# A change to a kernel

A Trainium2 kernel in raw Bass. Each change is traced through the code before it is run; then its result is given, and at the end why.

## The inputs

From the reference program:

~~~python
kernel_name = 'mk_macaron_d1_jaxref_r8_c119d0'
~~~

The reference program's inputs, by name, type and shape:

~~~text
L0_attn_hidden_states: float32 [4, 512, 256]
L0_attn_wq_a: float32 [256, 64]
L0_attn_q_a_norm_w: float32 [64]
L0_attn_wq_b: float32 [64, 2048]
L0_attn_wkv_a: float32 [256, 128]
L0_attn_kv_a_norm_w: float32 [64]
L0_attn_wkv_b: float32 [64, 2048]
L0_attn_wo: float32 [1024, 256]
L0_ffn_gate_kernel: float32 [256, 8]
L0_ffn_w0_kernel: float32 [8, 256, 512]
L0_ffn_w1_kernel: float32 [8, 256, 512]
L0_ffn_wo_kernel: float32 [8, 512, 256]
~~~

## The kernel

This version passes the check below. Parts that the changes do not touch are left out, as marked.

~~~python
import math
from contextlib import ExitStack
import numpy as np
import concourse.bass as bass
from concourse import mybir
F32 = mybir.dt.float32
F32R = mybir.dt.float32r
I32 = mybir.dt.int32
U32 = mybir.dt.uint32
ALU = mybir.AluOpType
ACT = mybir.ActivationFunctionType
AX = mybir.AxisListType
P = 128
B, S, D = 4, 512, 256
T = B * S
NT = T // P
GT = S // P
NG = NT // GT
KC = D // P
E, TOPK, MLP = 8, 2, 512
# ... lines 21 to 24 left out
ROW = D + 2
SKIP = 1 << 20
WEXP = 2 * KC * MLP + MC * D
WPIECE = WEXP // 3
NH, HD, ROPE = 16, 64, 64
HALF = ROPE // 2
PAIRS = NH // 2
# ... lines 32 to 39 stand in the diff
    extra, inter = 1.0 / base ** ex, 1.0 / (factor * base ** ex)
    corr = lambda rot: ROPE * math.log(orig / (rot * 2 * math.pi)) / (2 * math.log(base))
    low, high = max(math.floor(corr(fast)), 0), min(math.ceil(corr(slow)), ROPE - 1)
    if low == high:
        high = high + 0.001
    ramp = np.clip((np.arange(HALF, dtype=np.float64) - low) / (high - low), 0.0, 1.0)
    freq = inter * ramp + extra * (1.0 - ramp)
    ang = np.outer(np.arange(S, dtype=np.float64), freq)
# ... lines 48 to 77 left out
class Steps:
    def __init__(self, eng, sem):
        self.eng, self.sem, self.done = eng, sem, 0
    def step(self, ins):
        ins.then_inc(self.sem, 1)
        self.done += 1
    def settle(self):
        self.eng.wait_ge(self.sem, self.done)
def build(nc, x_in, wq_a, qn_w, wq_b, wkv_a, kvn_w, wkv_b, wo, gate, w0, w1, wout, const, ids_in, out):
# ... lines 87 to 91 left out
    with ctx:
        def sb(name, shape, dt=F32):
            return ctx.enter_context(nc.sbuf_tensor(name, shape, dt))
        def sem(name):
            return ctx.enter_context(nc.semaphore(name))
        def sems(name, n):
            return [sem(f"{name}{k}") for k in range(n)]
        bank = [ctx.enter_context(nc.psum_tensor(f"bank{k}", [P, 512], F32)) for k in range(8)]
        wraw = sb("expert_weights", [P, 2, WEXP])
        whi = sb("expert_weights_high", [P, 2 * WEXP], F32R)
        wlo = sb("expert_weights_low", [P, 2 * WEXP], F32R)
        parts = sb("split_rows_and_inner", [P, 2 * (3 * D + MLP)], F32R)
# ... lines 104 to 113 left out
        zrow = sb("empty_rows", [P, ROW])
# ... lines 115 to 117 left out
        split = nc.alloc_sbuf_tensor_at("shared_split", [P, F32R_SHARED], F32R, offset=shared_at + 4 * F32_SHARED)
        used = [0]
# ... lines 120 to 128 left out
        def area(at, shape, parts=P):
            n = int(np.prod(shape))
            v = shared[0:parts, at:at + n]
            names = "abcd"[:len(shape)]
            return v.rearrange(f"p ({' '.join(names)}) -> p {' '.join(names)}", **dict(zip(names, shape)))
        def split_area(t, at, shape):
            n = int(np.prod(shape))
            names = "abcd"[:len(shape)]
            return t[:, at:at + n].rearrange(f"p ({' '.join(names)}) -> p {' '.join(names)}", **dict(zip(names, shape)))
# ... lines 138 to 184 left out
        psum = [tiny([8]) for _ in range(2)]
        pinv = [tiny([8]) for _ in range(2)]
        xgroup = [area(u * GT * D, [GT, D]) for u in range(2)]
        xall = area(0, [NT, D])
        o = NT * D
        stage_q = area(o, [NH * 2 * HD])
        stage_kv = area(o + 2048, [NH * 2 * HD], HD)
        stage_o = area(o + 4096, [NH, D], HD)
        qnT = area(o + 8192, [NH, HD], HD)
        knT = area(o + 9216, [NH, HD], HD)
        vT = area(o + 10240, [NH, HD], HD)
        o = 2 * GT * D
        ge_tab = area(o, [TILES, E])
        o = 2 * GT * D
        xslot = [area(o + k * ROW, [ROW]) for k in range(3)]
        o += 3 * ROW + 2
        gated = area(o, [MLP])
        inter = area(o + MLP, [MLP])
# ... lines 203 to 209 stand in the diff
        psq = area(m + 1792, [GT, 3 * HD])
        keys = area(m + 2560, [GT, 3 * HD])
        cqn = area(m + 3328, [GT, P])
# ... lines 213 to 230 stand in the diff
        attl = [late[:, 0:PAIRS * S].rearrange("p (a n) -> p a n", a=PAIRS), area(F32_SHARED, [PAIRS, S])]
        x2group = [late[:, PAIRS * S + k * GT * D:PAIRS * S + (k + 1) * GT * D].rearrange("p (a n) -> p a n", a=GT)
                   for k in range(2)]
        xTr = [wvo[:, 0:KC * S // D, :].rearrange("p a n -> p (a n)").rearrange("p (c n) -> p c n", c=KC),
               area(F32_SHARED + PAIRS * S, [KC, S])]
        const_in, x_in_sem = sem("const_in"), sems("x_group_in", NG)
        attw_in, xd_copied = sem("attw_in"), sem("xd_copied")
        zrow_ready = sem("zrow_ready")
        own_v, own_a = sem("own_v"), sem("own_a")
# ... lines 240 to 258 left out
        added = [sems(f"added{f}_", 3) for f in range(2)]
        scaled_w, fold_psum, wt_sb = sem("scaled_w"), sem("fold_psum"), sem("wt_sb")
# ... lines 261 to 275 stand in the diff
        attl_in = sems("attl_in", 2)
        wo_psum, x2_ready, out_stored = sem("wo_psum"), sem("x2_ready"), sems("out_stored", 2)
        block = ctx.enter_context(nc.Block())
        def expert_steps(eng, step):
# ... lines 280 to 282 left out
            with eng.Fori(1, TILES // 3 - 1) as i:
# ... lines 284 to 287 left out
        def head_pairs(eng, pair):
            for p in range(4):
                pair(p, p % 2)
            with eng.Fori(0, (NPAIR - 6) // 2) as i:
                for v in range(2):
                    pair(i * 2 + 4 + v, v)
            for p in (NPAIR - 2, NPAIR - 1):
# ... lines 295 to 300 stand in the diff
            return isinstance(i, int) and 3 * i + k == TILES - 1
        @block.sync
        def _(sp):
# ... lines 304 to 317 left out
            def load_expert(f, e):
                to = wraw[:, bass.ds(e % 2, 1), :].rearrange("p a n -> p (a n)")
                for at, w, chunks, n in ((0, w0, KC, MLP), (KC * MLP, w1, KC, MLP), (2 * KC * MLP, wout, MC, D)):
                    sp.dma_start(to[:, at:at + chunks * n].rearrange("p (c n) -> p c n", c=chunks),
                                 w[bass.ds(e, 1)].rearrange("a (c p) n -> p (a c) n", p=P)).then_inc(w_in[f], 16)
# ... lines 323 to 326 left out
            for k in range(SPARE):
                at = E * REGION + k * P
                sp.dma_start(xs[at:at + P, :], zrow[:, :]).then_inc(tails_zeroed[0], 16)
            def moe(f):
                sp.wait_ge(tables_ready[f], 1)
                for e in range(E):
                    n = sp.value_load(cnt_i[0:1, e:e + 1], min_val=0, max_val=T)
                    sp.dma_start(xs[bass.ds(n + e * REGION, P), :], zrow[:, :]).then_inc(tails_zeroed[f], 16)
# ... lines 335 to 338 left out
                def load_rows(t, v, again):
# ... lines 340 to 342 left out
                    sp.dma_start(xslot[v], xs[bass.ds(at, P), :]).then_inc(slots_in[f][v], 16)
# ... lines 344 to 368 left out
            def store(p, par, ready):
                at = sp.snap(p * P) if not isinstance(p, int) else p * P
                sp.wait_ge(att_ready, ready)
                sp.dma_start(atd[bass.ds(at, P), :], att[par]).then_inc(att_stored[par], 16)
            def spread(p, par):
                at = p if isinstance(p, int) else sp.snap(p)
                sp.wait_ge(invT_sb, p + 1)
                sp.dma_start(invd[bass.ds(at, 1), :].rearrange("a (k q) -> (a k) q", k=8), invT).then_inc(inv_stored, 16)
                sp.wait_ge(inv_stored, (p + 1) * 16)
                for hh in range(2):
                    sp.dma_start(inv[par][hh * HD:(hh + 1) * HD], invd[bass.ds(at, 1), hh * S:(hh + 1) * S].to_broadcast([HD, S])).then_inc(inv_in[par], 16)
# ... lines 380 to 385 left out
            with sp.Fori(0, NPAIR // 2 - 2) as i:
                turn(i)
            def load_x(g):
# ... lines 389 to 391 left out
                sp.dma_start(x2group[g % 2], xd[g * S:(g + 1) * S, :]
                             .rearrange("(t p) d -> p t d", p=P)).then_inc(x_in_sem[g % 2], 16)
            def load_attended(g):
                if g > 1:
                    sp.wait_ge(wo_psum, (g - 1) * GT)
                for v in range(2):
                    sp.wait_ge(att_stored[v], 16 * (g + 1) * PAIRS // 2)
                sp.dma_start(attl[g % 2], atd[g * PAIRS * P:(g + 1) * PAIRS * P, :]
                             .rearrange("(a p) s -> p a s", p=P)).then_inc(attl_in[g % 2], 16)
            load_x(0)
# ... lines 402 to 408 stand in the diff
            for g in range(NG):
                sp.wait_ge(x2_ready, g * GT + GT)
# ... lines 411 to 421 left out
        def _(pool):
            nc.gpsimd.memset(zrow[:, 0:D + 1], 0.0).then_inc(zrow_ready, 1)
            nc.gpsimd.memset(zrow[:, D + 1:ROW].bitcast(I32), SKIP).then_inc(zrow_ready, 1)
            def root(n, at, count):
                nc.gpsimd.tensor_tensor(rstd[:, bass.ds(at, count)], veps[:, bass.ds(at, count)],
# ... lines 427 to 436 left out
            def add_results(f, dst):
                def turn(i):
                    for v in range(3):
# ... lines 440 to 443 left out
                        nc.gpsimd.indirect_dma_start(
                            out=dst, out_offset=bass.IndirectOffsetOnAxis(
                                ap=tag[v][:, 1:2].bitcast(U32), axis=0),
                            in_=ysb[v], in_offset=None, bounds_check=T - 1, oob_is_err=False,
                            compute_op=ALU.add).then_inc(added[f][v], 16)
# ... lines 449 to 454 left out
                root(0, g * GT, GT)
            for g in range(NG):
# ... lines 457 to 478 stand in the diff
                pool.wait_ge(ropeB_sb, p + 1)
                nc.gpsimd.tensor_tensor(rope, ropeA, ropeB, ALU.add).then_inc(rope_ready, 1)
            def rope_lower(p, par):
                for hh in range(2):
                    rows_ = slice(hh * HD, (hh + 1) * HD)
                    pool.wait_ge(rope_high, p * 2 + hh + 1)
                    if hh == 1:
                        pool.wait_ge(rope_low, p * 2 + 1)
# ... lines 487 to 510 stand in the diff
            for g in range(NG):
                pool.wait_ge(var2_ready, g + 1)
                nc.gpsimd.tensor_tensor(rrms, rvar, minus_half[:, 0:GT * 3].rearrange("p (a b) -> p a b", a=GT),
                                        ALU.pow).then_inc(rms_ready, 1)
                if g + 2 < NG:
# ... lines 516 to 529 stand in the diff
                last = among(p, NPAIR - 1)
                if not last:
                    rope_sum(p + 1)
# ... lines 533 to 545 stand in the diff
                for v in range(2):
                    pair(i * 2 + 4 + v, v, i + 2)
# ... lines 548 to 554 stand in the diff
            for g in range(NG):
# ... lines 556 to 565 left out
        def _(act):
            own = Steps(act, own_a)
            def copy_rows(f, g):
                act.wait_ge(xn_ready[2 * f], g + 1)
                nc.scalar.copy(rows[g % 3][:, :, 1, 0:D], rows[g % 3][:, :, 0, 0:D]).then_inc(xn_copied[f], 1)
            def xt_out(n, g, dst, freed):
                act.wait_ge(xn_psum[n], g * 2 + 1)
                act.wait_ge(freed, g)
                nc.scalar.copy(dst[:, 0, :], bank[0][:, :]).then_inc(xn_sb0[n], 1)
# ... lines 575 to 577 left out
            def fold_out(k, b, dst):
                for half in range(2):
                    act.wait_ge(fold_psum, 2 * k + half + 1)
                    nc.scalar.copy(dst[:, half * 8:half * 8 + 8, :].rearrange("p h n -> p (h n)"),
                                   bank[b + half][0:HD, :]).then_inc(wt_sb, 1)
# ... lines 583 to 608 left out
            for k in range(2):
                act.wait_ge(fold_psum, 6 + k + 1)
                src = bank[6 + k][:, :].rearrange("p (a h n) -> p a h n", a=4, h=2)
# ... lines 612 to 615 left out
            for k in range(4):
                act.wait_ge(fold_psum, 8 + k + 1)
                nc.scalar.copy(wvo[:, 2 * k:2 * k + 2, :].rearrange("p a n -> p (a n)"), bank[k][:, :]).then_inc(folded_w, 1)
                split_high(0, (2 + k) // 3, (2 + k) % 3)
            def moe(f):
                def xt_high(t, v):
                    act.wait_ge(xt_psum[f], t + 1)
                    nc.scalar.copy(xTh[:, v, :, :].rearrange("p c n -> p (c n)"), bank[0][:, 0:D]).then_inc(xth_sb[f], 1)
                def it_high(t):
                    act.wait_ge(it_psum[f], t + 1)
                    nc.scalar.copy(interTh[:, :, :].rearrange("p c n -> p (c n)"), bank[6][:, :]).then_inc(ith_sb[f], 1)
# ... lines 627 to 645 left out
                for e in range(0 if f == 0 else 2):
                    act.wait_ge(w_in[f], 48 * 2)
                    for piece in range(3):
                        split_high(f, e, piece)
# ... lines 650 to 654 left out
            for g in range(NG):
                act.wait_ge(proj_psum, g + 1)
                act.wait_ge(keys_ready, g)
                nc.scalar.copy(proj[:, 0:2, :].rearrange("p t n -> p (t n)"), bank[2][:, 0:6 * HD]).then_inc(proj_sb, 1)
# ... lines 659 to 661 left out
                nc.scalar.copy(kEh[:, g, :], bank[4][:, :]).then_inc(k_high, 1)
# ... lines 663 to 680 stand in the diff
                nc.scalar.copy(qh[par][hh][rows_], bank[7][rows_, :]).then_inc(qz_high, 1)
            def queries_rope(p, par, hh):
# ... lines 683 to 694 stand in the diff
                nc.scalar.copy(invT, bank[7][0:8, 0:P]).then_inc(invT_sb, 1)
            def pair(p, par):
# ... lines 697 to 709 stand in the diff
                        queries_rope(p + 1, 1 - par, k - 3)
                    if k == 5 and not first:
# ... lines 712 to 714 left out
            for hh in range(2):
# ... lines 716 to 722 stand in the diff
                xt_out(2, g, xTr[1], logits_psum[1])
# ... lines 724 to 726 left out
        def _(dve):
            own = Steps(dve, own_v)
            V = nc.vector
            def ln_stats(x, at, tiles, signal):
# ... lines 731 to 733 left out
                for j in range(tiles):
                    own.step(V.bn_aggr(mv[:, bass.ds(at + j, 1), :].rearrange("p a b -> p (a b)"), stats[:, j, :]))
                own.settle()
                ins = V.tensor_scalar(veps[:, bass.ds(at, tiles)],
                                      mv[:, bass.ds(at, tiles), 1:2].rearrange("p a b -> p (a b)"),
                                      LN_EPS, None, ALU.add)
# ... lines 740 to 755 left out
            def choose(f, g):
# ... lines 757 to 768 left out
                V.tensor_tensor(diff.unsqueeze(2), top[:, :, 1:2], top[:, :, 0:1], ALU.subtract).then_inc(diff_ready[f], 1)
# ... lines 770 to 774 left out
                V.tensor_tensor(mask, hot1, hot2, ALU.add).then_inc(mask_ready[f], 1)
# ... lines 776 to 786 left out
            def find_slots(f, g):
# ... lines 788 to 793 left out
                V.tensor_tensor(carry, carry, msum, ALU.add).then_inc(carry_ready[f], 1)
# ... lines 795 to 846 left out
            def split_low(f, e, piece):
                par = e % 2
                dve.wait_ge(whi_ready[f], e * 3 + piece + 1)
                V.tensor_tensor(wlo[:, bass.ds(par * WEXP + piece * WPIECE, WPIECE)],
                                wraw[:, bass.ds(par, 1), piece * WPIECE:(piece + 1) * WPIECE].rearrange("p a n -> p (a n)"),
                                whi[:, bass.ds(par * WEXP + piece * WPIECE, WPIECE)].bitcast(F32),
                                ALU.subtract).then_inc(wlo_ready[f], 1)
            def moe(f):
                def xt_low(t, v):
                    dve.wait_ge(xth_sb[f], t + 1)
                    V.tensor_tensor(xTl[:, v, :, :].rearrange("p c n -> p (c n)"), bank[0][:, 0:D],
                                    xTh[:, v, :, :].rearrange("p c n -> p (c n)").bitcast(F32), ALU.subtract).then_inc(xt_sb[f], 1)
                def it_low(t):
                    dve.wait_ge(ith_sb[f], t + 1)
                    V.tensor_tensor(interTl[:, :, :].rearrange("p c n -> p (c n)"), bank[6][:, :],
                                    interTh[:, :, :].rearrange("p c n -> p (c n)").bitcast(F32), ALU.subtract).then_inc(it_sb[f], 1)
# ... lines 863 to 926 left out
            for two in range(2):
                src = q_rope_w[:, :, :, HD + two:2 * HD:2]
# ... lines 929 to 941 left out
            def squares(g):
# ... lines 943 to 948 left out
                own.step(V.tensor_reduce(ssq, psq.rearrange("p t (a n) -> p t a n", a=3), AX.X, ALU.add))
                own.settle()
                V.tensor_scalar(rvar, ssq, 1.0 / HD, RMS_EPS, ALU.mult, ALU.add).then_inc(var2_ready, 1)
            def make_keys(g):
                x1, x2 = proj[:, :, HD:2 * HD:2], proj[:, :, HD + 1:2 * HD:2]
                own.step(V.tensor_tensor(rt[0], x1, kcos, ALU.mult))
                own.step(V.tensor_tensor(rt[1], x2, ksin, ALU.mult))
# ... lines 956 to 962 stand in the diff
                dve.wait_ge(rms_ready, g + 1)
                r_kv = rrms[:, :, 0:1].to_broadcast([P, GT, HD])
                for k in range(2):
                    own.step(V.tensor_tensor(cqn[:, :, k * HD:(k + 1) * HD], proj[:, :, 2 * HD:3 * HD],
                                             rrms[:, :, 2:3].to_broadcast([P, GT, HD]), ALU.mult))
                V.tensor_tensor(keys[:, :, HD:2 * HD], proj[:, :, 0:HD], r_kv, ALU.mult).then_inc(keys_ready, 1)
            def lower_keys(g):
                for high, low, b in ((kEh, kEl, 4), (kOh, kOl, 5)):
                    dve.wait_ge(k_high, g * 3 + b - 3)
                    V.tensor_tensor(low[:, g, :], bank[b][:, :], high[:, g, :].bitcast(F32), ALU.subtract)
                dve.wait_ge(k_high, g * 3 + 3)
                V.tensor_tensor(cq[HD:P, g, :], bank[6][HD:P, :], cq[HD:P, g, :].bitcast(F32),
                                ALU.subtract).then_inc(k_low, 1)
# ... lines 976 to 989 left out
            def ropes(p, which):
                if which == 0:
                    dve.wait_ge(qa_psum, p + 1)
                    if not among(p, 0):
# ... lines 994 to 998 left out
            def latent_lower(p, par, hh):
                rows_ = (slice(HD, P), slice(0, HD))[hh]
# ... lines 1001 to 1027 stand in the diff
                        ropes(p + 1, k - 1 if first else 1)
                    if k in (3, 4) and not last and not first:
                        latent_lower(p + 1, 1 - par, k - 3)
                    if k == 4 and not first:
# ... lines 1032 to 1050 stand in the diff
                if g >= 0:
                    if part == 0:
                        xt_out(2, g, xTr[1])
                    elif part == 1:
                        choose(1, g)
                    elif part == 2:
                        find_slots(1, g)
            for g in range(NG):
                x = x2group[g % 2]
                dve.wait_ge(x_in_sem[g % 2], (g // 2 + 4) * 16)
                for j in range(GT):
                    t = g * GT + j
                    dve.wait_ge(wo_psum, t + 1)
                    V.tensor_tensor(x[:, j, :], x[:, j, :], bank[5 + j % 2][:, 0:D], ALU.add).then_inc(x2_ready, 1)
# ... lines 1065 to 1075 left out
        def _(pe):
            mm, tr = nc.tensor.matmul, nc.tensor.transpose
# ... lines 1078 to 1092 left out
            def ranks(f, g):
# ... lines 1094 to 1100 left out
                mm(bank[3][:, 0:GT * E].rearrange("p (t e) -> p t e", e=E), ones,
                   carry.unsqueeze(1).to_broadcast([P, GT, E]), start=False, stop=True).then_inc(ranks_psum[f], 1)
            def counts(f):
                pe.wait_ge(carry_ready[f], NG)
                mm(bank[3][:, 0:E], ones, carry, start=True, stop=True).then_inc(counts_psum[f], 1)
            def moe(f):
# ... lines 1107 to 1121 left out
                def hidden(t, v, at, part, between):
# ... lines 1123 to 1128 left out
                    for c in range(KC):
                        high, low = xTh[:, v, c, :], xTl[:, v, c, :]
# ... lines 1131 to 1231 left out
            def project(g):
# ... lines 1233 to 1235 left out
                for j in range(GT):
                    for c in range(KC):
                        last = mm(bank[2 + j // 2][:, (j % 2) * 3 * HD:(j % 2 + 1) * 3 * HD],
                                  xnT[:, c, j * P:(j + 1) * P], wproj[:, c, :], start=(c == 0), stop=(c == KC - 1))
                last.then_inc(proj_psum, 1)
            def transpose_keys(g):
                pe.wait_ge(keys_ready, g + 1)
                pe.wait_ge(k_low, g)
                for j in range(GT):
                    tr(bank[4][:, j * P:(j + 1) * P], keys[:, j, 0:P], ident)
                    tr(bank[5][:, j * P:(j + 1) * P], keys[:, j, HD:HD + P], ident)
# ... lines 1247 to 1251 left out
            for g in range(NG):
                if g + 1 < NG:
                    project(g + 1)
                transpose_keys(g)
                if g + 2 < NG:
# ... lines 1257 to 1263 stand in the diff
                    if not among(p, 0):
                        pe.wait_ge(qz_low, p * 2)
                    if not among(p, 0, 1, 2):
# ... lines 1267 to 1277 stand in the diff
                high, low = (flat(t[:, bass.ds(p // PAIRS, 1), :]) for t in ((kEh, kOh)[hh], (kEl, kOl)[hh]))
                q_high, q_low = (t[par][hh][:, qt * P:(qt + 1) * P] for t in (qh, ql))
                mm(bank[k % 4][:, :], q_high, high, start=True, stop=False)
                mm(bank[k % 4][:, :], q_high, low, start=False, stop=False)
                mm(bank[k % 4][:, :], q_low, high, start=False, stop=True).then_inc(s_psum, 1)
# ... lines 1283 to 1307 stand in the diff
                tr(bank[7][0:8, 0:P], pinv[par], ident).then_inc(invT_psum, 1)
            def pair(p, par):
                first, last = among(p, 0), among(p, NPAIR - 1)
                for k in range(8):
                    transposed(p, k, first)
                    if k < 6:
                        scores(p, par, k + 2)
# ... lines 1315 to 1346 stand in the diff
                        xn_transpose(2, g)
                    elif part == 1:
                        logits(1, g)
                    elif part == 2:
                        ranks(1, g)
            for g in range(NG):
                pe.wait_ge(attl_in[g % 2], g // 2 * 16 + 16)
# ... lines 1354 to 1361 stand in the diff
                                  start=(a == 0), stop=(a == PAIRS - 1))
                    last.then_inc(wo_psum, 1)
                    second_route(g - 1, j)
            for part in range(3):
                second_route(NG - 1, part)
# ... lines 1367 to 1383 left out
~~~

## The check

Each version is built for the chip and then run in the instruction-level simulator with its race detector on. The run must end, and the outputs must be finite and agree with the reference within bounds. A version can fail by a data race, a semaphore race, a deadlock, NaN or inf, wrong values, a read of memory that it has not written, or a refusal by the build. The simulator fills memory that was never written with NaN and refuses most reads of bytes that still belong to an earlier tile. The race detector takes semaphore waits and drains, with what follows from them, as order. Queue order serves between TensorE's matmuls and transposes, except in the row-tile case below; on another engine it does not order a compute instruction's write after an earlier compute instruction's read, whatever the distance. It also counts as data races, when nothing orders them, two engines on one PSUM bank and 32-partition quadrant, reads included; two matmuls from different row tiles of one tiling mode into one bank and quadrant; and two Pool instructions in which different Q7 cores both read or both write the same 16 partitions, the cores being counted from each operand's start partition. A wait on an engine's compute instruction covers its earlier compute instructions. Most reads of SBUF or PSUM bytes last written under another tensor's name are refused, padding included.

## Change 1, to the kernel above

~~~diff
--- before.py
+++ after.py
@@ -32,8 +32,10 @@
 SCALE = (HD + ROPE) ** -0.5
 NPAIR = B * PAIRS
 LN_EPS, RMS_EPS = 1e-5, 1e-6
-F32_SHARED = 13 * S + P
-F32R_SHARED = 4 * GT * 3 * HD + 8 * S + 2 * GT * 2 * P + 2 * 3 * P
+F32_SHARED = 11 * S + P
+PT_WORDS = 2 * 2 * GT * 2 * P
+F32R_SHARED = 8 * S + PT_WORDS + (B + 2) * GT * HD + 4 * 3 * P
+BY_ACT, BY_DVE = (0, 1, 4, 7), (2, 3, 5, 6)
 def rope_tables():
     base, factor, fast, slow, orig, mscale = 10000.0, 40.0, 32.0, 1.0, 512, 0.707
     ex = np.arange(0, ROPE, 2, dtype=np.float64) / ROPE
@@ -203,7 +205,6 @@
         ysb = [area(o + 2 * MLP + k * D, [D]) for k in range(3)]
         kEh, kOh, cq = (split_area(whi, k * B * S, [B, S]) for k in range(3))
         kEl, kOl = (split_area(wlo, k * B * S, [B, S]) for k in range(2))
-        vh, vl = (split_area(wlo, 2 * B * S + k * B * GT * HD, [B, GT, HD]) for k in range(2))
         m = F32_SHARED
         xnT = area(m, [KC, S])
         proj = area(m + 1024, [GT, 3 * HD])
@@ -213,18 +214,19 @@
         rt = [area(m + 3840 + k * GT * HALF, [GT, HALF]) for k in range(4)]
         prob = [area(k * S, [S]) for k in range(2)]
         ropeA, ropeB, rope = (area((2 + k) * S, [S]) for k in range(3))
-        raw, rawl, inv, att = ([area((5 + 2 * n + k) * S, [S]) for k in range(2)] for n in range(4))
-        invT = area(13 * S, [P], 8)
+        raw, inv, att = ([area((5 + 2 * n + k) * S, [S]) for k in range(2)] for n in range(3))
+        invT = area(11 * S, [P], 8)
         o = 0
         qh, ql = ([[split_area(split, o + (4 * k + 2 * par + hh) * S, [S]) for hh in range(2)] for par in range(2)]
                   for k in range(2))
         o += 8 * S
-        pTh = [split_area(split, o + k * GT * 2 * P, [GT, 2 * P]) for k in range(2)]
-        pTl = [split_area(parts, k * GT * 2 * P, [GT, 2 * P]) for k in range(2)]
-        o += 2 * GT * 2 * P
-        vcur = [split_area(split, o + par * 2 * GT * 3 * HD, [2, GT, 3 * HD]) for par in range(2)]
-        o += 4 * GT * 3 * HD
-        wch, wcl = (split_area(split, o + k * 3 * P, [3, P]) for k in range(2))
+        pT = [[area(F32_SHARED + o + (half * 2 + hh) * GT * 2 * P, [GT, 2 * P]) for hh in range(2)] for half in range(2)]
+        o += PT_WORDS
+        values = area(F32_SHARED + o, [B, GT, HD])
+        o += B * GT * HD
+        vcur = [area(F32_SHARED + o + par * GT * HD, [GT, HD]) for par in range(2)]
+        o += 2 * GT * HD
+        wch, wcl = ([split_area(split, o + (2 * k + par) * 3 * P, [3, P]) for par in range(2)] for k in range(2))
         xTh, xTl = (split_area(parts, k * 3 * D, [3, KC, P]) for k in range(2))
         interTh, interTl = (split_area(parts, 6 * D + k * MLP, [MC, P]) for k in range(2))
         late = wraw[:, :, :].rearrange("p a n -> p (a n)")
@@ -261,15 +263,14 @@
         folded_w, wa_ready = sem("folded_w"), sem("wa_ready")
         proj_psum, proj_sb, var2_ready, rms_ready = sem("proj_psum"), sem("proj_sb"), sem("var2_ready"), sem("rms_ready")
         keys_ready, kT_psum = sem("keys_ready"), sem("kT_psum")
-        k_high, k_low, v_split = sem("keys_high"), sem("keys_low"), sem("values_split")
+        k_high, k_low, v_kept = sem("keys_high"), sem("keys_low"), sem("values_kept")
         wc_high, wc_low_due, wcur_ready = (sem(f"query_weights_{k}") for k in ("high", "low_due", "ready"))
         qa_psum, qb_psum, qz_psum = sem("qa_psum"), sem("qb_psum"), sem("qz_psum")
         ropeA_sb, ropeB_sb, rope_ready = sem("ropeA_sb"), sem("ropeB_sb"), sem("rope_ready")
         qz_high, qz_low, rope_high, rope_low = sem("qz_high"), sem("qz_low"), sem("rope_high"), sem("rope_low")
-        vcur_ready = sem("values_ready")
         s_psum, max_ready, exp_ready = sem("s_psum"), sem("max_ready"), sem("exp_ready")
-        pT_psum, pT_high, pT_low = sem("pT_psum"), sem("pT_high"), sem("pT_low")
-        o_psum, raw_sb, rawl_sb, raw_added = sem("o_psum"), sem("raw_sb"), sem("raw_low_sb"), sem("raw_added")
+        pT_psum, pT_by_act, pT_by_dve = sem("pT_psum"), sem("pT_by_act"), sem("pT_by_dve")
+        o_psum, raw_sb, vcur_ready = sem("o_psum"), sem("raw_sb"), sem("values_ready")
         pinv_ready, invT_psum, invT_sb, inv_stored = sem("pinv_ready"), sem("invT_psum"), sem("invT_sb"), sem("inv_stored")
         inv_in = sems("inv_in", 2)
         att_ready, att_stored = sem("att_ready"), sems("att_stored", 2)
@@ -295,6 +296,13 @@
                 pair(p, p % 2)
         def among(p, *these):
             return isinstance(p, int) and p in these
+        def tile(k):
+            return k % 2, k // 2
+        def wait_pT(eng, p, k):
+            if k in BY_ACT:
+                eng.wait_ge(pT_by_act, p * len(BY_ACT) + BY_ACT.index(k) + 1)
+            else:
+                eng.wait_ge(pT_by_dve, p * len(BY_DVE) + BY_DVE.index(k) + 1)
         def is_first(i, k):
             return isinstance(i, int) and (i, k) == (0, 0)
         def is_last(i, k):
@@ -402,7 +410,7 @@
             load_attended(0)
             load_x(1)
             turn(NPAIR // 2 - 2)
-            sp.wait_ge(o_psum, NPAIR * 4)
+            sp.wait_ge(o_psum, NPAIR * 2)
             load_attended(1)
             for v in range(2):
                 store(NPAIR - 2 + v, v, NPAIR - 1 + v)
@@ -457,22 +465,19 @@
                 scatter(0, g)
             pool.wait_ge(xd_copied, 16)
             add_results(0, xd)
-            def load_weights(p, used):
+            def load_weights(p, par, used):
                 a = p % PAIRS if isinstance(p, int) else pool.snap(p % PAIRS)
                 src = wpair[:, bass.ds(a, 1), :, :].rearrange("p a s n -> p (a s) n")
                 if used is not None:
                     pool.wait_ge(qz_psum, used)
-                nc.gpsimd.tensor_copy(wch, src).then_inc(wc_high, 1)
+                nc.gpsimd.tensor_copy(wch[par], src).then_inc(wc_high, 1)
                 pool.wait_ge(wc_high, p + 1)
                 pool.sem_inc(wc_low_due, 1)
-                nc.gpsimd.tensor_tensor(wcl, src, wch.bitcast(F32), ALU.subtract).then_inc(wcur_ready, 1)
+                nc.gpsimd.tensor_tensor(wcl[par], src, wch[par].bitcast(F32), ALU.subtract).then_inc(wcur_ready, 1)
             def load_values(p, par, used):
                 if used is not None:
                     pool.wait_ge(o_psum, used)
-                high, low = (src[:, bass.ds(p // PAIRS, 1), :, :] for src in (vh, vl))
-                nc.gpsimd.tensor_copy(vcur[par][:, :, :, HD:2 * HD], high.to_broadcast([P, 2, GT, HD]))
-                nc.gpsimd.tensor_copy(vcur[par][:, 0, :, :].rearrange("p t (n c) -> p t n c", n=3)[:, :, 0:3:2, :],
-                                      low.rearrange("p a t n -> p t a n").to_broadcast([P, GT, 2, HD])).then_inc(vcur_ready, 1)
+                nc.gpsimd.tensor_copy(vcur[par].unsqueeze(1), values[:, bass.ds(p // PAIRS, 1), :, :]).then_inc(vcur_ready, 1)
             def rope_sum(p):
                 if not among(p, 0):
                     pool.wait_ge(rope_low, p * 2)
@@ -487,24 +492,15 @@
                     nc.gpsimd.tensor_tensor(ql[par][hh][rows_], rope[rows_], qh[par][hh][rows_].bitcast(F32),
                                             ALU.subtract).then_inc(rope_low, 1)
                 pool.wait_ge(rope_low, p * 2 + 2)
-            def add_lower(p, par):
-                pool.wait_ge(raw_sb, p * 2 + 2)
-                pool.wait_ge(rawl_sb, p * 2 + 2)
-                nc.gpsimd.tensor_tensor(raw[par], raw[par], rawl[par], ALU.add).then_inc(raw_added, 1)
             def multiply(p, par, fills, stored):
                 if stored is not None:
                     pool.wait_ge(att_stored[par], stored)
                 pool.wait_ge(inv_in[par], fills * 32)
-                pool.wait_ge(raw_added, p + 1)
+                pool.wait_ge(raw_sb, p + 1)
                 nc.gpsimd.tensor_tensor(att[par], raw[par], inv[par], ALU.mult).then_inc(att_ready, 1)
             pool.wait_ge(folded_w, 2)
             pool.wait_ge(wa_ready, 1)
-            for par in range(2):
-                for at in (0, 2 * HD):
-                    last = nc.gpsimd.tensor_copy(vcur[par][:, 1, :, at:at + HD],
-                                                 zrow[:, 0:HD].unsqueeze(1).to_broadcast([P, GT, HD]))
-            last.then_inc(v_split, 1)
-            load_weights(0, None)
+            load_weights(0, 0, None)
             for g in range(2):
                 pool.wait_ge(veps_ready[1], g + 1)
                 root(1, 0, GT)
@@ -516,14 +512,10 @@
                     pool.wait_ge(veps_ready[1], g + 3)
                     root(1, 0, GT)
                 pool.wait_ge(keys_ready, g + 1)
-                nc.gpsimd.tensor_copy(vh[:, g, :, :], keys[:, :, HD:2 * HD]).then_inc(v_split, 1)
-                pool.wait_ge(v_split, g * 2 + 2)
-                nc.gpsimd.tensor_tensor(vl[:, g, :, :], keys[:, :, HD:2 * HD], vh[:, g, :, :].bitcast(F32),
-                                        ALU.subtract).then_inc(v_split, 1)
-                if g == 0:
-                    pool.wait_ge(v_split, 3)
-                    load_values(0, 0, None)
-            load_weights(1, 1)
+                nc.gpsimd.tensor_copy(values[:, g, :, :], keys[:, :, HD:2 * HD]).then_inc(v_kept, 1)
+            pool.wait_ge(v_kept, B)
+            load_values(0, 0, None)
+            load_weights(1, 1, None)
             rope_sum(0)
             rope_lower(0, 0)
             def pair(p, par, half):
@@ -533,13 +525,10 @@
                 if not among(p, 0, 1):
                     multiply(p - 2, par, half, None if among(p, 2, 3) else (half - 1) * 16)
                 if not among(p, NPAIR - 2, NPAIR - 1):
-                    load_weights(p + 2, p + 2)
+                    load_weights(p + 2, par, p + 1)
                 if not last:
                     rope_lower(p + 1, 1 - par)
-                if not among(p, 0):
-                    add_lower(p - 1, 1 - par)
-                if not last:
-                    load_values(p + 1, 1 - par, None if among(p, 0) else p * 4)
+                    load_values(p + 1, 1 - par, None if among(p, 0) else p * 2)
             for p in range(4):
                 pair(p, p % 2, p // 2)
             with pool.Fori(0, (NPAIR - 6) // 2) as i:
@@ -548,7 +537,6 @@
             for p in (NPAIR - 2, NPAIR - 1):
                 pair(p, p % 2, p // 2)
             multiply(NPAIR - 2, 0, NPAIR // 2, (NPAIR // 2 - 1) * 16)
-            add_lower(NPAIR - 1, 1)
             multiply(NPAIR - 1, 1, NPAIR // 2, (NPAIR // 2 - 1) * 16)
             pool.wait_ge(veps_ready[2], 1)
             root(2, 0, GT)
@@ -663,18 +651,21 @@
                 nc.scalar.copy(kOh[:, g, :], bank[5][:, :]).then_inc(k_high, 1)
                 nc.scalar.copy(cq[:, g, :], bank[6][:, :]).then_inc(k_high, 1)
             def exp(s, k, par, first):
+                hh, qt = tile(k % 8)
                 act.wait_ge(max_ready, s + 1)
                 if not first:
                     act.wait_ge(pT_psum, s - 1)
                 nc.scalar.activation(prob[k % 2], bank[k % 4][:, :], ACT.Exp,
                                      bias=negmax[:, k % 8:k % 8 + 1],
-                                     accum_out=psum[par][:, k % 8:k % 8 + 1]).then_inc(exp_ready, 1)
-            def high_probs(p, k, first):
+                                     accum_out=psum[par][:, hh * GT + qt:hh * GT + qt + 1]).then_inc(exp_ready, 1)
+            def copy_pT(p, k, first):
+                hh, qt = tile(k)
+                half = qt // 2
                 act.wait_ge(pT_psum, p * 8 + k + 1)
-                if k % 2 == 0 and not (first and k < 4):
-                    act.wait_ge(o_psum, p * 4 + k // 2 - 1)
-                nc.scalar.copy(pTh[k // 2 % 2][:, :, (k % 2) * P:(k % 2 + 1) * P],
-                               bank[4 + k % 2][:, :].rearrange("p (c n) -> p c n", c=GT)).then_inc(pT_high, 1)
+                if k in (BY_ACT[0], BY_ACT[2]) and not first:
+                    act.wait_ge(o_psum, p * 2 + half - 1)
+                nc.scalar.copy(pT[half][hh][:, :, (qt % 2) * P:(qt % 2 + 1) * P],
+                               bank[4 + k % 2][:, :].rearrange("p (c n) -> p c n", c=GT)).then_inc(pT_by_act, 1)
             def queries_latent(p, par, hh):
                 act.wait_ge(qz_psum, p + 1)
                 rows_ = (slice(HD, P), slice(0, HD))[hh]
@@ -683,12 +674,6 @@
                 act.wait_ge(rope_ready, p + 1)
                 rows_ = (slice(0, HD), slice(HD, P))[hh]
                 nc.scalar.copy(qh[par][hh][rows_], rope[rows_]).then_inc(rope_high, 1)
-            def take_output(p, par, hh):
-                rows_ = slice(hh * HD, (hh + 1) * HD)
-                act.wait_ge(o_psum, p * 4 + hh * 2 + 2)
-                if hh == 0 and not among(p, 0, 1):
-                    act.wait_ge(att_ready, p - 1)
-                nc.scalar.copy(raw[par][rows_], bank[6][rows_, :]).then_inc(raw_sb, 1)
             def take_inverse(p):
                 act.wait_ge(invT_psum, p + 1)
                 act.wait_ge(inv_stored, p * 16)
@@ -697,13 +682,10 @@
                 first, last = among(p, 0), among(p, NPAIR - 1)
                 for k in range(8):
                     s = p * 8 + k
-                    if k == 2 and not first:
-                        take_output(p - 1, 1 - par, 1)
-                    if k == 6:
-                        take_output(p, par, 0)
                     if not (last and k == 7):
                         exp(s + 1, k + 1, par if k < 7 else 1 - par, first and k < 1)
-                    high_probs(p, k, first)
+                    if k in BY_ACT:
+                        copy_pT(p, k, first)
                     if k in ((3, 4) if first else (2, 3)) and not last:
                         queries_latent(p + 1, 1 - par, k - (3 if first else 2))
                     if k in (3, 4) and not last:
@@ -716,7 +698,6 @@
                 queries_rope(0, 0, hh)
             exp(0, 0, 0, True)
             head_pairs(act, pair)
-            take_output(NPAIR - 1, 1, 1)
             take_inverse(NPAIR - 1)
             for g in range(NG):
                 copy_rows(1, g)
@@ -956,7 +937,7 @@
                 own.step(V.tensor_tensor(rt[2], x2, kcos, ALU.mult))
                 own.step(V.tensor_tensor(rt[3], x1, ksin, ALU.mult))
                 own.settle()
-                dve.wait_ge(v_split, g * 2 + 1)
+                dve.wait_ge(v_kept, g)
                 for at in (0, 2 * HD):
                     own.step(V.tensor_tensor(keys[:, :, at:at + HALF], rt[0], rt[1], ALU.subtract))
                     own.step(V.tensor_tensor(keys[:, :, at + HALF:at + HD], rt[2], rt[3], ALU.add))
@@ -1001,27 +982,27 @@
                 dve.wait_ge(qz_high, p * 2 + 1 + hh)
                 V.tensor_tensor(ql[par][hh][rows_], bank[7][rows_, :], qh[par][hh][rows_].bitcast(F32),
                                 ALU.subtract).then_inc(qz_low, 1)
-            def take_output(p, par, hh):
-                rows_, low_rows = slice(hh * HD, (hh + 1) * HD), slice((1 - hh) * HD, (2 - hh) * HD)
-                dve.wait_ge(o_psum, p * 4 + hh * 2 + 2)
-                if hh == 0 and not among(p, 0, 1):
+            def take_output(p, par):
+                dve.wait_ge(o_psum, p * 2 + 2)
+                if not among(p, 0, 1):
                     dve.wait_ge(att_ready, p - 1)
-                V.tensor_copy(rawl[par][rows_], bank[6][low_rows, :]).then_inc(rawl_sb, 1)
-            def low_probs(p, k):
-                dve.wait_ge(pT_high, p * 8 + k + 1)
-                at = slice((k % 2) * P, (k % 2 + 1) * P)
-                V.tensor_tensor(pTl[k // 2 % 2][:, :, at], bank[4 + k % 2][:, :].rearrange("p (c n) -> p c n", c=GT),
-                                pTh[k // 2 % 2][:, :, at].bitcast(F32), ALU.subtract).then_inc(pT_low, 1)
+                V.tensor_copy(raw[par], bank[6][:, :]).then_inc(raw_sb, 1)
+            def copy_pT(p, k, first):
+                hh, qt = tile(k)
+                half = qt // 2
+                dve.wait_ge(pT_psum, p * 8 + k + 1)
+                if k in (BY_DVE[0], BY_DVE[2]) and not first:
+                    dve.wait_ge(o_psum, p * 2 + half - 1)
+                V.tensor_copy(pT[half][hh][:, :, (qt % 2) * P:(qt % 2 + 1) * P],
+                              bank[4 + k % 2][:, :].rearrange("p (c n) -> p c n", c=GT)).then_inc(pT_by_dve, 1)
             def invert_sums(p, par):
                 dve.wait_ge(exp_ready, p * 8 + 8)
                 V.reciprocal(pinv[par], psum[par]).then_inc(pinv_ready, 1)
             def pair(p, par):
                 first, last = among(p, 0), among(p, NPAIR - 1)
                 for k in range(8):
-                    if k == 2 and not first:
-                        take_output(p - 1, 1 - par, 1)
-                    if k == 6:
-                        take_output(p, par, 0)
+                    if k == 4 and not first:
+                        take_output(p - 1, 1 - par)
                     if k == 7 and not among(p, NPAIR - 2, NPAIR - 1):
                         ropes(p + 2, 0)
                     if k in ((1, 2) if first else (1,)) and not last:
@@ -1032,19 +1013,20 @@
                         invert_sums(p - 1, 1 - par)
                     if not (last and k >= 6):
                         row_max(p * 8 + k + 2, k + 2)
-                    low_probs(p, k)
+                    if k in BY_DVE:
+                        copy_pT(p, k, first)
                     if k in (3, 4) and first:
                         latent_lower(p + 1, 1 - par, k - 3)
             ropes(0, 0)
             ropes(0, 1)
-            dve.wait_ge(v_split, B * 2 + 1)
+            dve.wait_ge(v_kept, B)
             latent_lower(0, 0, 0)
             latent_lower(0, 0, 1)
             row_max(0, 0)
             row_max(1, 1)
             head_pairs(dve, pair)
             invert_sums(NPAIR - 1, 1)
-            take_output(NPAIR - 1, 1, 1)
+            take_output(NPAIR - 1, 1)
             own.step(V.memset(carry, 0.0))
             own.settle()
             def second_route(g, part):
@@ -1257,7 +1239,7 @@
                     xn_transpose(1, g + 2)
             def flat(v):
                 return v.rearrange("p a n -> p (a n)")
-            def queries(p, part):
+            def queries(p, par, part):
                 src = flat(cq[:, bass.ds(p // PAIRS, 1), :])
                 if part == 0:
                     pe.wait_ge(wcur_ready, p + 1)
@@ -1267,11 +1249,11 @@
                         pe.wait_ge(invT_sb, p - 2)
                 else:
                     pe.wait_ge((ropeA_sb, ropeB_sb)[part - 1], p + 1)
-                mm(bank[7][:, :], wch[:, part, :], src, start=True, stop=False)
-                mm(bank[7][:, :], wcl[:, part, :], src, start=False, stop=True)\
+                mm(bank[7][:, :], wch[par][:, part, :], src, start=True, stop=False)
+                mm(bank[7][:, :], wcl[par][:, part, :], src, start=False, stop=True)\
                     .then_inc((qa_psum, qb_psum, qz_psum)[part], 1)
             def scores(p, par, k):
-                hh, qt = k // 4, k % 4
+                hh, qt = tile(k)
                 if k == 0:
                     pe.wait_ge(rope_low, p * 2 + 2)
                     pe.wait_ge(qz_low, p * 2 + 2)
@@ -1283,25 +1265,26 @@
             def transposed(p, k, first):
                 s = p * 8 + k
                 pe.wait_ge(exp_ready, s + 1)
-                if not (first and k < 2):
-                    pe.wait_ge(pT_low, s - 1)
+                if k > 1:
+                    wait_pT(pe, p, k - 2)
+                elif not first:
+                    wait_pT(pe, p - 1, k + 6)
                 for c in range(GT):
                     last = tr(bank[4 + k % 2][:, c * P:(c + 1) * P], prob[k % 2][:, c * P:(c + 1) * P], ident)
                 last.then_inc(pT_psum, 1)
-            def attend(p, par, half, piece, first=False):
-                hh, at = half // 2, slice((half % 2) * 2 * P, (half % 2 + 1) * 2 * P)
-                if piece == 0:
+            def attend(p, par, half, c, first=False):
+                at = slice(half * 2 * P, (half + 1) * 2 * P)
+                if c == 0:
                     if half == 0:
                         pe.wait_ge(vcur_ready, p + 1)
-                    pe.wait_ge(pT_low, p * 8 + half * 2 + 2)
-                    if half % 2 == 0 and not (first and half == 0):
-                        pe.wait_ge(raw_sb, p * 2 + hh)
-                        pe.wait_ge(rawl_sb, p * 2 + hh)
-                cols = slice((1 - hh) * HD, (1 - hh) * HD + P)
-                for c in (2 * piece, 2 * piece + 1):
-                    mm(bank[6][:, at], vcur[par][:, 0, c, cols], pTh[half % 2][:, c, :], start=(c == 0), stop=False)
-                    last = mm(bank[6][:, at], vcur[par][:, 1, c, cols], pTl[half % 2][:, c, :], start=False, stop=(c == GT - 1))
-                if piece == 1:
+                    for n in (0, 1):
+                        wait_pT(pe, p, (BY_ACT, BY_DVE)[n][half * 2 + 1])
+                    if half == 0 and not first:
+                        pe.wait_ge(raw_sb, p)
+                for hh in range(2):
+                    last = mm(bank[6][hh * HD:(hh + 1) * HD, at],
+                              vcur[par][:, c, :], pT[half][hh][:, c, :], start=(c == 0), stop=(c == GT - 1))
+                if c == GT - 1:
                     last.then_inc(o_psum, 1)
             def inverse_transpose(p, par):
                 pe.wait_ge(pinv_ready, p + 1)
@@ -1315,32 +1298,33 @@
                     elif not last:
                         scores(p + 1, 1 - par, k - 6)
                     if k == 2 and not first and not last:
-                        queries(p + 1, 2)
+                        queries(p + 1, 1 - par, 2)
                     if k == 5 and not first:
                         if not last:
                             pe.wait_ge(qz_low, p * 2 + 4)
                         inverse_transpose(p - 1, 1 - par)
                     if k == 6 and not among(p, NPAIR - 2, NPAIR - 1):
-                        queries(p + 2, 0)
-                    if k > 1:
-                        attend(p, par, k // 2 - 1, k % 2, first)
-                    elif not first:
-                        attend(p - 1, 1 - par, 3, k)
+                        queries(p + 2, par, 0)
+                    if k < 4 and not first:
+                        attend(p - 1, 1 - par, 1, k)
+                    if k > 4:
+                        attend(p, par, 0, k - 5, first)
+                    if k == 7:
+                        attend(p, par, 0, 3, first)
                     if k < 3 and first:
-                        queries(1, k)
+                        queries(1, 1, k)
                     if k == 0 and not first and not last:
-                        queries(p + 1, 1)
+                        queries(p + 1, 1 - par, 1)
             pe.wait_ge(k_low, B)
-            pe.wait_ge(v_split, 1)
             for part in range(3):
-                queries(0, part)
+                queries(0, 0, part)
             scores(0, 0, 0)
             scores(0, 0, 1)
             head_pairs(pe, pair)
             pe.wait_ge(invT_sb, NPAIR - 1)
             inverse_transpose(NPAIR - 1, 1)
-            for piece in range(2):
-                attend(NPAIR - 1, 1, 3, piece)
+            for c in range(GT):
+                attend(NPAIR - 1, 1, 1, c)
             def second_route(g, part):
                 if g >= 0:
                     if part == 0:
@@ -1354,8 +1338,7 @@
                 for j in range(GT):
                     t = g * GT + j
                     if t == 1:
-                        pe.wait_ge(raw_sb, 2 * NPAIR)
-                        pe.wait_ge(rawl_sb, 2 * NPAIR)
+                        pe.wait_ge(raw_sb, NPAIR)
                     pe.wait_ge(x2_ready, max(t - 1, 0))
                     for a in range(PAIRS):
                         last = mm(bank[5 + j % 2][:, 0:D], attl[g % 2][:, a, j * P:(j + 1) * P], wvo[:, a, :],
~~~

### Trace

1. The hunks in order.
- Constants: F32_SHARED becomes 11·512+128 = 5760 (was 6784). F32R_SHARED becomes 4096+4096+1536+1536 = 11264 (was 9984). BY_ACT and BY_DVE are new.
- Views: vh, vl, rawl, pTh and pTl go. pT[half][hh], values and vcur become F32 areas, and wch/wcl get two parities.
- Semaphores: v_split becomes v_kept, pT_high/pT_low become pT_by_act/pT_by_dve, and raw_added, rawl_sb go.
- Helpers: tile(k) and wait_pT.
- SP: the wait on o_psum becomes 64.
- Pool: load_weights by parity; load_values is one copy; add_lower and the zeroing of vcur go.
- ACT: the column of psum changes, copy_pT takes four tiles, take_output goes.
- DVE: take_output covers the whole bank, copy_pT takes four tiles, the v_kept waits change.
- PE: queries by parity, scores by tile(k), attend is a plain F32 product into bank 6 halves, and the waits after the loop change.

2. Layout. In the split part: qh/ql 0..4096, pT 4096..8192, values 8192..9216, vcur 9216..9728, wch/wcl 9728..11264. The last view ends exactly at F32R_SHARED. In the low part, raw, inv and att fill 2560..5632, and invT takes 5632..5760, which ends at F32_SHARED. The sum goes from 16768 to 17024 words, 1 KiB more per partition. The other tensors are partly left out, so no total can be formed.

3. Do older views collide with the moved ones? Staging ends at vT: 4096+11264 = 15360. Absolutely, values lies at 13952..14976, vcur at 14976..15488 and wch from 15488. `load_weights(0, 0, None)` writes only above 15360. values and vcur are written after keys_ready, long after the fold that read vT. The key scratch (xnT to rt) ends at m+4352, below values at m+8192. rt overlaps pT[0][0], but the first copy_pT needs pT_psum, and PE first passed `pe.wait_ge(k_low, B)`, which follows DVE's use of rt.

4. Tensor names. pT, values and vcur are written and read through area, hence `shared`; qh, ql, wch and wcl stay with `split`. attl[1] covers only qh/ql and is both filled and read through area. Each new view is written whole before use: values by four copies, vcur by one of shape [P,1,4,64] on both sides, each pT[half][hh] by two tiles of 128 columns.

5. Keys. `dve.wait_ge(v_kept, g)` stands before the writes of keys: g=0 passes, g=1 needs copy 0, g=3 needs copy 2. Pool waits for v_kept 4 before load_values(0), a Pool read behind Pool writes. DVE waits for v_kept 4 before latent_lower puts ql over keys. Would a missing pass of zeroing matter? No reader of a zero column is left.

6. Query weights. wch[1] for pair 1 is loaded with no wait into fresh bytes. In pair p, `load_weights(p + 2, par, p + 1)` overwrites the set of pair p; qz_psum = p+1 means queries(p, ., 2) is complete, the set's last read. Pair 0 waits for 1, pair 10 for 11, pair 29 for 30. queries(p+2, par, 0) and queries(p+1, 1-par, 1 or 2) pick the matching parity, and pair 1 uses 1.

7. Order of tiles. k = 0..7 gives (hh,qt) = (0,0),(1,0),(0,1),(1,1),(0,2),(1,2),(0,3),(1,3). scores takes hh and qt from this. negmax stays by k on both sides. The sums go to column hh·4+qt, so pinv transposed gives rows hh·4+qt, and spread reads invd at hh·S. That fits the inverse.

8. Transposes and bank 4/5. transposed(k) waits for copy k-2: transposed(2) for ACT count 4p+1, transposed(4) for DVE 4p+1, transposed(5) for DVE 4p+2, transposed(6) for ACT 4p+3, transposed(7) for DVE 4p+3. The next pair's k=0 waits for tile 6 (DVE 4p+4), k=1 for tile 7 (ACT 4p+4). Each copy waits for pT_psum of its own tile, so no engine reads a bank while PE writes it. ACT and DVE may copy at once, but only from different banks, unless a transpose lies between, and then the wait separates them.

9. Reuse of pT. Half 0 holds tiles 0..3, half 1 tiles 4..7. ACT tile 0 and DVE tile 2 wait for o_psum 2p-1, which is half 0 of p-1. ACT tile 4 and DVE tile 5 wait for 2p, half 1 of p-1. Tiles 1, 3, 7 and 6 come behind those waits on the same queue. In pair 0 nothing was read. attend half 0 waits for tiles 1 and 3, half 1 for tiles 7 and 6; a wait covers the engine's earlier copies.

10. Bank 6. Can a start flag erase a sum? Per c, hh=0 writes partitions 0..63 and hh=1 64..127. The Trainium skill's page on PSUM says a first matmul clears the bits over the bank for only the quadrants written, so the two hh groups are independent. Half 0 ends (k=7 does c=2 and c=3) before half 1 starts in the next pair, so clearing bits leaves finished data intact. Stationary is [128,64], moving [128,256], both F32, output [64,256] at partition 0 or 64: legal column tiles, and all 128 rows are contracted, so no row-tile conflict arises. The page on the tensor engine says matmuls complete in program order, so the increment on the last hh=1 matmul covers hh=0.

11. Evacuation. take_output(p-1) in DVE pair p at k=4 waits for o_psum 2p, reached at PE k=3 of pair p. attend(p, half 0) at k=5 waits for raw_sb p. Pair 1: o_psum 2, then raw_sb 1. Pair 31 likewise, and the tail makes raw_sb 32, which the wo product waits for at t=1, bank 6. Bank 5 at t=0 was last read by ACT tile 7, which the final attend waited for. raw[par] is overwritten after att_ready p-1, i.e. multiply(p-2); multiply reads after raw_sb p+1.

12. vcur reuse: load_values(p+1) waits for o_psum 2p, both halves of p-1, the last user of vcur[1-par]. PE reaches that at k=3 and needs vcur[1-par] only at k=5 of pair p+1. PE up to k=3 wants nothing from Pool that stands behind this copy: rope_lower(p+1) precedes it.

13. A circle elsewhere? DVE k=4 waits on PE k=3, which needs exp 3 (max from DVE k=1) and copy 1 (ACT). PE k=5 needs qz_low 2p+4, from DVE k=4 fed by ACT k=3, and pinv_ready p, also DVE k=4. PE k=6 needs rope_low from Pool, whose multiply(p-2) needs raw_sb p-1 of the previous pair. DVE k=6 row_max(8p+8) needs scores at PE k=6, which needs ACT tile 4 only. The tail: invert_sums(31) precedes take_output(31), and PE does inverse_transpose(31) before the last half. SP's 64 equals 32·2. The turn body is left out; what it waits for keeps its counts.

14. Removed DVE waits. Did low_probs hold back row_max? negmax column k is rewritten for s+8 after scores(s+8), which follows transposed(s+6) on PE and thereby exp_ready of s+6, well past exp s. psum[1-par] is read by invert_sums at DVE k=4, and exp at ACT k=7 waits for a max issued at k=6. Both hold without the old waits.

15. End of attention. xTr[1] lies on pT[0][0]; ACT's write waits for xn_psum of a transpose issued behind all attends. DVE follows the same signal as far as printed.

16. Weighing. No fault was met. The riskiest new access is the pair of column-tile products into bank 6 over pT, written by two engines; the loop `for n in (0, 1): wait_pT(...)` and `pe.wait_ge(raw_sb, p)` close it. What remains open is the 1 KiB of growth against an unseen total, and the omitted rows and turn code. The forecast is a pass.

Verdict before the run: it passes the check (chance of passing: 81 in 100).

### Result

The version passed the check. It also gave the right result on a Trainium2 chip.

## Why change 1 passed

A near version failed with a data race:

~~~text
PsumBankConflict: PSUM bank conflict (core 0): DVE READ(bank6) and the earlier PE WRITE(bank6) both use PSUM bank 6, partitions 0-31, and nothing orders them: the earlier instruction is PE instruction #1566 and engine DVE is only synchronized with PE instructions through #1554.
Prior Instruction I-8333 :  PE Matmult out=[dt.float32@bank6_set+256:[[512, 64], [1, 256]]] in=[dt.float32@shared_set+12160:[[16256, 128], [1, 256]], dt.float32@shared_set+15040:[[16256, 128], [1, 64]]] start_tensor_calc=False stop_tensor_calc=False tile_size=(128, 64) tile_position=(0, 0) 
[cut]
~~~

From that version to this one (the hunks that bear on the fault; 12 others are left out):

~~~diff
--- before.py
+++ after.py
@@ -983,15 +983,14 @@
                 V.tensor_tensor(ql[par][hh][rows_], bank[7][rows_, :], qh[par][hh][rows_].bitcast(F32),
                                 ALU.subtract).then_inc(qz_low, 1)
-            def take_output(p, par, half):
-                at = slice(half * 2 * P, (half + 1) * 2 * P)
-                dve.wait_ge(o_psum, p * 2 + half + 1)
-                if half == 0 and not among(p, 0, 1):
+            def take_output(p, par):
+                dve.wait_ge(o_psum, p * 2 + 2)
+                if not among(p, 0, 1):
                     dve.wait_ge(att_ready, p - 1)
-                V.tensor_copy(raw[par][:, at], bank[6][:, at]).then_inc(raw_sb, 1)
+                V.tensor_copy(raw[par], bank[6][:, :]).then_inc(raw_sb, 1)
             def copy_pT(p, k, first):
                 hh, qt = tile(k)
                 half = qt // 2
                 dve.wait_ge(pT_psum, p * 8 + k + 1)
-                if k in (BY_DVE[0], 4) and not first:
+                if k in (BY_DVE[0], BY_DVE[2]) and not first:
                     dve.wait_ge(o_psum, p * 2 + half - 1)
                 V.tensor_copy(pT[half][hh][:, :, (qt % 2) * P:(qt % 2 + 1) * P],
@@ -1003,6 +1002,6 @@
                 first, last = among(p, 0), among(p, NPAIR - 1)
                 for k in range(8):
-                    if k in (1, 5) and not first:
-                        take_output(p - 1, 1 - par, k // 4)
+                    if k == 4 and not first:
+                        take_output(p - 1, 1 - par)
                     if k == 7 and not among(p, NPAIR - 2, NPAIR - 1):
                         ropes(p + 2, 0)
@@ -1282,6 +1280,6 @@
                     for n in (0, 1):
                         wait_pT(pe, p, (BY_ACT, BY_DVE)[n][half * 2 + 1])
-                    if not first:
-                        pe.wait_ge(raw_sb, p * 2 + half - 1)
+                    if half == 0 and not first:
+                        pe.wait_ge(raw_sb, p)
                 for hh in range(2):
                     last = mm(bank[6][hh * HD:(hh + 1) * HD, at],
@@ -1307,16 +1305,18 @@
                         inverse_transpose(p - 1, 1 - par)
                     if k == 6 and not among(p, NPAIR - 2, NPAIR - 1):
-                        queries(p + 2, 0)
-                    if k > 3:
-                        attend(p, par, 0, k - 4, first)
-                    elif not first:
-                        attend(p - 1, 1 - par, 1, k, among(p, 1))
+                        queries(p + 2, par, 0)
+                    if k < 4 and not first:
+                        attend(p - 1, 1 - par, 1, k)
+                    if k > 4:
+                        attend(p, par, 0, k - 5, first)
+                    if k == 7:
+                        attend(p, par, 0, 3, first)
                     if k < 3 and first:
-                        queries(1, k)
+                        queries(1, 1, k)
                     if k == 0 and not first and not last:
-                        queries(p + 1, 1)
+                        queries(p + 1, 1 - par, 1)
             pe.wait_ge(k_low, B)
             for part in range(3):
-                queries(0, part)
+                queries(0, 0, part)
             scores(0, 0, 0)
             scores(0, 0, 1)
~~~

The place most easily broken is bank 6. PE writes its column halves `at` in turn, and DVE evacuates it. DVE's only read follows `dve.wait_ge(o_psum, p * 2 + 2)`, so both halves of the pair are complete. PE's next write, half 0 of the following pair, follows `if half == 0 and not first: pe.wait_ge(raw_sb, p)`. Half 1 needs no wait of its own, because no DVE read lies between the halves.

The near version read each half separately. `take_output(p - 1, 1 - par, k // 4)` at k=1 read half 0 after o_psum reached 2(p-1)+1, while PE was issuing half 1. Half 1's guard, `pe.wait_ge(raw_sb, p * 2 + half - 1)`, covered reads only up to the previous pair. The message's write is at `bank6_set+256`, half 1. Its operands at 12160 and 15040 are c=1 of `pT[1][0]` and `vcur[0]`. DVE was synchronized only through #1554, not #1566. The DVE read's columns are cut off, but a read of that pair's half 1 waits for o_psum 2(p-1)+2, which covers this write, so the partner is the read of half 0.

The deciding rule is in the check, the message and the PSUM skill page: two engines need order per bank and 32-partition quadrant, even at disjoint columns. That page says such overlap raises an error on trn2. The passing version also ran correctly on the chip.

The trace in hindsight. The forecast was right. Step 11 decided it: o_psum 2p before the read, raw_sb p before the next half 0, with step 10 placing half 0's end before half 1's start. It did not consider reading by halves, which is the near version's fault.

Step 13 is false at "needs ACT tile 4 only": `scores(p + 1, 1 - par, 0)` also waits for rope_low 2p+4 and qz_low 2p+4, `transposed(6)` waits for exp_ready 8p+7, and the earlier attend at k=5 for tiles 1 and 3. No cycle follows.

The pass settles the doubts about the 1 KiB of growth and the omitted `turn` body for this build and run. Steps 3, 13 and 15 leaned partly on left-out code.

To carry over. When a PSUM bank is filled and evacuated in column halves, check that every read of one half is ordered against writes to the other half by bank and quadrant, not by columns.
